# A change to a kernel

A Trainium2 kernel in raw Bass. Each change is traced through the code before it is run; then its result is given, and at the end why.

## The kernel

This version passes the check below. Parts that the changes do not touch are left out, as marked.

~~~python
import numpy as np
import concourse.bass as bass
from concourse import mybir
from contextlib import ExitStack
F32 = mybir.dt.float32
BF16 = mybir.dt.bfloat16
I32 = mybir.dt.int32
U8 = mybir.dt.uint8
ALU = mybir.AluOpType
ACT = mybir.ActivationFunctionType
AX = mybir.AxisListType
P = 128
D = 256
DE = 64
F = D + DE
GT = 1664
G = 8
RG = 8
OG = 4
PT = 2
BY_ROW = 32
SP_EACH = 6
ROW = 4 * D
XS = 5
IN_RING = 4
AT_ONCE = 6
EG = 3
RAW_EG = 2
AHEAD = 2
SPLIT = 3
LAG = 5
EPS_IN = 1e-5
EPS = 1e-6
def sizes(n_nodes, n_edges):
    nb = -(-n_nodes // P)
    per_load = max(k for k in range(1, 8) if nb % k == 0)
    return nb, (per_load, -(-n_edges // P)), -(-n_edges // (P * GT)) * GT
def build(nc, x, src, dst, edges, w_message, w_mlp, feature_params, row_params, out, NB, XB, T):
    NG = T // G
    RT = RG * G
    ROUNDS = NG // RG
    XB, real = XB
    ENDS = min(max(real - (NG - 1) * G, 1), G)
    NX = NB // XB
    RAWS = RG + RAW_EG
    FIRST = RG + EG
    LOOP = 3 * RG
    LOOPS = (NG - FIRST - 1) // LOOP
    MID = LOOPS * 3
    TAIL = NG - FIRST - MID * RG
    LATE = RG - TAIL
    SP_TILES = MID * RG // SP_EACH
    SP_FIRST = TAIL - 1
    def by_sp(h):
        return h % SP_EACH == SP_FIRST
    SP_AT = {h % RG: h for h in range(LOOP) if by_sp(h)}
    UNITS = []
    for n in range(NX):
        UNITS.append(("chunk", n))
        if n >= 3 and n % 2 == 1 and n < NX - 1:
            UNITS.append(("raw", sum(kind == "raw" for kind, _ in UNITS)))
    UNITS += [("raw", k) for k in range(sum(kind == "raw" for kind, _ in UNITS), RAWS)]
    EAGER = (1,)
    WIDE = max(XB, G)
    def buffer_of(n):
        return n if n < IN_RING else IN_RING + (n - IN_RING) % XS
    def use_of(n):
        return 1 if n < IN_RING else (n - IN_RING) // XS + 1
    USES = [sum(buffer_of(n) == s for n in range(NX)) for s in range(IN_RING + XS)]
    PAIRS = G // PT
    AT, VSEL, CLOSES, VISIT, W = G, G + 1, G + 2, G + 3, G + 4
    PARAMS = 16 * 5
    h_table = nc.dram_tensor("h_table", (NB * P, D), F32, kind="Internal").ap()
    dump = nc.dram_tensor("dump", (P, D), F32, kind="Internal").ap()
# ... lines 75 to 80 left out
    with ctx:
        def sb(name, shape, dt=F32):
            return ctx.enter_context(nc.sbuf_tensor(name, shape, dt))
        def bank(name, shape=(P, 512)):
            return ctx.enter_context(nc.psum_tensor(name, list(shape), F32))
        def sem(name):
            return ctx.enter_context(nc.semaphore(name))
        steer = sb("steer", [1, NG, W], I32)
        ring = sb("ring", [P, RT, F])
        ring_flat = ring[:, :, :].rearrange("p t f -> p (t f)")
        E_, D_, C_, B_, A_ = range(LAG)
        def in_ring(first, n):
            return [ring[:, first + k, 0:D] for k in range(n)]
        v_end, z_end, uT_end = (dict(zip((B_, A_), in_ring(k, 2))) for k in (0, 2, 4))
# ... lines 95 to 103 left out
        src_all = sb("src_all", [P, NG, G], I32)
        dst_f = sb("dst_f", [P, T])
        dst_rel = sb("dst_rel", [P, T + AHEAD * G])
        blk = sb("blk", [P, T + 1])
        xs_flat = sb("xs", [P, XS * XB * D + D])
        xs = xs_flat[:, 0:XS * XB * D].rearrange("p (s b d) -> p s b d", b=XB, d=D)
        h_end, x_end, hb_end = xs[:, 2, 0:LAG, :], xs[:, 3, 0:LAG, :], xs[:, 4, 0:LAG, :]
        extra = xs_flat[:, 0:EG * G * F].rearrange("p (t f) -> p t f", f=F)
        EARLY = 3
        early_rows = xs_flat[0:1, EG * G * F:EG * G * F + EARLY * len(SP_AT) * P].bitcast(I32)
        late_rows = xs_flat[0:1, RAW_EG * G * F:RAW_EG * G * F + (LOOPS - EARLY) * len(SP_AT) * P].bitcast(I32)
        src_bytes = sb("src_bytes", [P, SP_TILES], I32)
        def staged(n):
            if n >= IN_RING:
                return xs[:, (n - IN_RING) % XS, :, :]
            first = (RG - IN_RING + n) * G * F
            return ring_flat[:, first:first + XB * D].rearrange("p (b d) -> p b d", d=D)
        def raw_tile(n, j):
            return ring[:, n * G + j, :] if n < RG else extra[:, (n - RG) * G + j, :]
# ... lines 123 to 140 left out
        visit_sel = sb("visit_sel", [1, NB], I32)
        whole_f = sb("whole_f", [1, 4])
        whole = sb("whole", [1, 4], I32)
        spans = sb("spans", [P, NG])
        widest = sb("widest", [P, 1])
        highest = sb("highest", [P, 1])
        wrong = sb("wrong", [P, 2])
        n_wrong = sb("n_wrong", [P, 1])
        narrow = sb("narrow", [P, 1])
        ok = sb("ok", [P, 1])
        per_block = sb("per_block", [P, 1])
        ok_i = sb("ok_i", [P, 1], I32)
        opened_ok = sb("opened_ok", [1, NG])
        blk_sum = sb("blk_sum", [1, NG])
        at_f = sb("at_f", [1, NG])
        at_g = sb("at_g", [1, NG])
# ... lines 157 to 169 left out
        rows = sb("rows", [P, 3 * D])
        b2_row = rows[:, 2 * D:3 * D]
        S_cur = sb("S_cur", [P, F])
        ST = sb("ST", [P, 3, P])
# ... lines 174 to 236 left out
        raw_in = [sem(f"raw_in{k}") for k in range(RAWS)]
        raw_ready = sem("raw_ready")
        row_src_in = sem("row_src_in")
        src_shifted = sem("src_shifted")
        src_bytes_ready = sem("src_bytes_ready")
        rows_in = [sem(f"rows_in{c}") for c in range(2)]
        gathered = [sem(f"gathered{q}") for q in range(RG * PAIRS)]
        edges_in = [sem(f"edges_in{k}") for k in range(RG)]
        extra_in = [sem(f"extra_in{q}") for q in range(PAIRS)]
        extra_edges_in = [sem(f"extra_edges_in{e}") for e in range(EG)]
        group_free = sem("group_free")
        onehots = sem("onehots")
        close_ready = sem("close_ready")
# ... lines 250 to 269 left out
        STEPS = 10
# ... lines 271 to 289 left out
        engines = ExitStack()
        block = engines.enter_context(nc.Block())
        steer_flat = steer[:, :, :].rearrange("a g n -> a (g n)")
        def registers(eng, n):
            return [eng.alloc_register(f"number{i}_of_{n}") for i in range(n)]
        def numbers(eng, regs, table, start, *tops):
            eng.load(regs, table[0:1, bass.ds(start, len(regs))])
            return [eng.snap(r, min_val=0, max_val=tops[min(k, len(tops) - 1)]) for k, r in enumerate(regs)]
        def floored(eng, to, n):
            eng.reg_alu(to, n, 0, ALU.max)
            return eng.snap(to, min_val=0, max_val=NB - 1)
        @block.sync
        def _(sp):
            def load_x(n):
                sp.dma_start(staged(n), x_rows[:, n * XB:(n + 1) * XB, :]).then_inc(x_in[buffer_of(n)], 16)
            def load_edges(k, g, count):
                sp.wait_ge(group_free, count)
                sp.dma_start(ring[:, k * G:(k + 1) * G, D:F], edges[0, :, bass.ds(g * G, G), :]
                             ).then_inc(edges_in[k], 16)
            def load_extra_edges(e):
                sp.dma_start(extra[:, e * G:(e + 1) * G, D:F], edges[0, :, (RG + e) * G:(RG + e + 1) * G, :]
                             ).then_inc(extra_edges_in[e], 16)
            def load_src(semaphore, first, end):
                sp.dma_start(src_all[:, first:end, :].rearrange("p g j -> p (g j)"), src[0, :, first * G:end * G]
                             ).then_inc(semaphore, 16)
            def load_params():
                sp.dma_start(rows[:, :], row_params.partition_broadcast(P)).then_inc(params_in, 16)
                sp.dma_start(fp[:, :, :], feature_params).then_inc(params_in, 16)
                sp.dma_start(wl[:, :, :, :].rearrange("p l c n -> p (l c) n"),
                             w_mlp.rearrange("(k p) n -> p k n", p=P)).then_inc(params_in, 16)
                sp.dma_start(wm[:, 0:2, :], w_message[0:D, :].rearrange("(c p) n -> p c n", p=P)).then_inc(params_in, 16)
                sp.dma_start(wm[0:DE, 2, :], w_message[D:F, :]).then_inc(params_in, 16)
# ... lines 322 to 350 left out
            def copy_addresses(table, first, count):
                for n in range(count):
                    sp.dma_start(table[:, n * P:(n + 1) * P], src_bytes[:, first + n:first + n + 1],
                                 allow_slow_non_contiguous=True).then_inc(row_src_in, 16)
                sp.wait_ge(row_src_in, 16 * (first + count))
            copy_addresses(early_rows, 0, EARLY * len(SP_AT))
            row_regs = registers(nc.sync, BY_ROW)
            h_bytes = h_table.rearrange("r d -> (r d)").bitcast(U8)
            def load_rows(table, n, slot, landed, between):
                for c in range(P // BY_ROW):
                    nc.sync.load(row_regs, table[0:1, bass.ds(n * P + c * BY_ROW, BY_ROW)])
                    for q in range(BY_ROW):
                        at = bass.RuntimeValue.of_register_unchecked(row_regs[q], min_val=0, max_val=(NB * P - 1) * ROW)
                        lane_at = c * BY_ROW + q
                        sp.dma_start(ring[lane_at:lane_at + 1, slot, 0:D].bitcast(U8),
                                     h_bytes[bass.ds(at, ROW)].rearrange("(a n) -> a n", a=1)
                                     ).then_inc(landed, 16)
                    between(c)
            def middle_edges(o, h):
                g = o * LOOP + FIRST + h
                load_edges(h % RG, g, g + 1)
            def three_rounds(o, table, n):
                for q in range(len(SP_AT)):
                    h = q * SP_EACH + SP_FIRST
                    load_rows(table, n + q, h % RG * G + G - 1, rows_in[q % 2], lambda c: middle_edges(o, h + 1 + c))
                    for ahead in range(P // BY_ROW, SP_EACH):
                        middle_edges(o, h + 1 + ahead)
            for h in range(SP_FIRST + 1):
                load_edges(h, FIRST + h, RG + h + 1)
            with nc.Fori(0, EARLY, engines=[mybir.EngineType.SP], hint_back_edge=True) as o:
                three_rounds(o, early_rows, o * len(SP_AT))
            sp.wait_ge(group_free, RG + FIRST)
            copy_addresses(late_rows, EARLY * len(SP_AT), (LOOPS - EARLY) * len(SP_AT))
            with nc.Fori(EARLY, LOOPS, engines=[mybir.EngineType.SP], hint_back_edge=True) as o:
                three_rounds(o, late_rows, o * len(SP_AT) - EARLY * len(SP_AT))
            sp.dma_start(h_end, h_blocks[:, NB - LAG:NB, :]).then_inc(end_rows_in, 16)
            sp.dma_start(x_end, x_blocks[:, NB - LAG:NB, :]).then_inc(end_rows_in, 16)
            sp.wait_ge(tables, 1)
            passes = numbers(nc.sync, registers(nc.sync, 1), whole, 0, NB)[0]
# ... lines 390 to 395 left out
            for k, b in enumerate((E_, D_, C_, B_, A_)):
                sp.wait_ge(end_out, k + 1)
                sp.dma_start(out_blocks[:, NB - LAG + b, :], o_end[b]).then_inc(end_stored, 16)
            sp.wait_ge(out_stored, 16 * (NB + 1))
        @block.gpsimd
        def _(pool):
            nc.gpsimd.iota(iota_i[:, :], pattern=[[1, P]], base=0, channel_multiplier=0)
            nc.gpsimd.iota(lane_i[:, :], pattern=[[1, 1]], base=0, channel_multiplier=1)
            nc.gpsimd.iota(parity_i[:, :], pattern=[[1, NB]], base=0, channel_multiplier=0)
            nc.gpsimd.iota(block_start_i[:, :], pattern=[[P, NB]], base=0, channel_multiplier=0).then_inc(iotas, 1)
            def gather(g, k, rows, semaphores, count=G):
                for j in range(count):
                    nc.gpsimd.indirect_dma_start(
                        out=ring[:, k * G + j, 0:D], out_offset=None, in_=rows,
                        in_offset=bass.IndirectOffsetOnAxis(ap=src_all[:, g, j:j + 1], axis=0),
                    ).then_inc(semaphores[j // PT], 16)
            def gather_extra(e):
                staged_until = -1
                for j in range(e * G, (e + 1) * G):
                    s = ((j + 1) * F - 1) // (XB * D)
                    if s > staged_until:
                        pool.wait_ge(h_stored[IN_RING + s], 16 * USES[IN_RING + s])
                        staged_until = s
                    nc.gpsimd.indirect_dma_start(
                        out=extra[:, j, 0:D], out_offset=None, in_=x,
                        in_offset=bass.IndirectOffsetOnAxis(ap=src_all[:, RG + e, j % G:j % G + 1], axis=0),
                    ).then_inc(raw_in[RG + e], 16)
            def landed(k):
                return gathered[k * PAIRS:(k + 1) * PAIRS]
            pool.wait_ge(raw_src_in, 16)
            for k in range(RG):
                pool.wait_ge(group_free, k + 1)
                if k >= RG - IN_RING:
                    pool.wait_ge(h_stored[k - RG + IN_RING], 16)
# ... lines 430 to 435 left out
            for g in range(RAWS, FIRST):
                for j in range(G):
                    nc.gpsimd.indirect_dma_start(
                        out=extra[:, (g - RG) * G + j, 0:D], out_offset=None, in_=h_table,
                        in_offset=bass.IndirectOffsetOnAxis(ap=src_all[:, g, j:j + 1], axis=0),
                    ).then_inc(extra_in[j // PT], 16)
            for g in range(FIRST, NG):
                k = (g - FIRST) % RG
                pool.wait_ge(group_free, g + 1 - (EG if g < FIRST + RG else 0))
                by_row = by_sp(g - FIRST) and g < NG - TAIL
                gather(g, k, h_table, landed(k), ENDS if g == NG - 1 else G - 1 if by_row else G)
            pool.wait_ge(tables, 1)
            passes = numbers(nc.gpsimd, registers(nc.gpsimd, 1), whole, 0, NB)[0]
            with nc.gpsimd.If(passes > 1):
                with nc.gpsimd.Fori(1, passes) as p:
                    for g in range(NG):
                        freed = nc.gpsimd.compute_val(p * NG + g + 1 + LATE)
                        pool.wait_ge(src_in, 16)
                        pool.wait_ge(group_free, freed)
                        gather(g, g % RG, h_table, landed(g % RG))
                nc.gpsimd.nop()
        def acc_of(at):
            return acc_banks[:, bass.ds(at, 1), 0:F].rearrange("p a f -> p (a f)")
        def open_acc(at):
            return nc.tensor.matmul(acc_of(at), zero_w[:, :], zero_row[:, :], start=True, stop=True, skip_group_check=True)
        def layer_matmuls(layer, u, to):
            for c in range(2):
                for k in range(2):
                    mm = nc.tensor.matmul(to[:, c * P:(c + 1) * P], wl[:, layer, k, c * P:(c + 1) * P],
                                          u[:, k * P:(k + 1) * P], start=(k == 0), stop=(k == 1))
            return mm
        def transposed(z, to):
            for c in range(2):
                t = nc.tensor.transpose(to[:, c * P:(c + 1) * P], z[:, c * P:(c + 1) * P], ident[:, :])
            return t
        def aggregated(ST, to):
            for c in range(3):
                m = min(P, F - c * P)
                mm = nc.tensor.matmul(to, ST[0:m, c, :], wm[0:m, c, :], start=(c == 0), stop=(c == 2))
            return mm
        def last_layer(u, to):
            for k in range(2):
                mm = nc.tensor.matmul(to, u[:, k * P:(k + 1) * P], wl[:, 2, k, :], start=(k == 0), stop=(k == 1))
            return mm
        def sums_transposed():
            for c in range(3):
                m = min(P, F - c * P)
                t = nc.tensor.transpose(st_bank[0:m, c * P:(c + 1) * P], S_cur[:, c * P:c * P + m], ident[:, :])
            return t
        def pe_visit(pe, n, sel, close):
            pe.wait_ge(z_ready, n + 1)
            transposed(z, zT).then_inc(zT_done, 1)
# ... lines 488 to 547 left out
        def _(pe):
# ... lines 549 to 558 left out
            def group(p, i, k, fetched, tiles=G):
# ... lines 560 to 606 left out
                def tile(j):
                    at = steered[j]
                    return nc.tensor.matmul(acc_of(at), onehot[:, hot + j, :], rhs[:, slot * G + j, :],
                                            start=False, stop=True, skip_group_check=True)
                def close():
                    pe.wait_ge(close_ready, visit + 1)
                    at = steered[AT]
                    sel = steered[VSEL]
                    closing = rhs[:, bass.ds(at + slot * G, 1), :].rearrange("p a f -> p (a f)")
                    nc.tensor.matmul(acc_of(sel), close_hot[:, :], closing, start=False, stop=True,
                                     skip_group_check=True).then_inc(block_closed, 1)
                def up_to_last(first):
                    for j in range(first, tiles - 1):
                        rows_of(j)
                        tile(j)
                    rows_of(tiles - 1)
# ... lines 623 to 630 left out
                else:
                    up_to_last(0)
                    with nc.tensor.If(closes > 0):
# ... lines 634 to 636 left out
                        pe_visit(pe, visit, steered[VSEL], close)
                tile(tiles - 1).then_inc(group_free, 1)
            def close_pass():
                nc.tensor.matmul(acc_of(nc.s_assert_within(tail_sel, 0, 1)), zero_w[:, :], zero_row[:, :], start=False,
                                 stop=True, skip_group_check=True).then_inc(block_closed, 1)
            def end_pass(p):
                pe_visit(pe, nc.s_assert_within(p + tail, 0, NB - 1), nc.s_assert_within(tail_sel, 0, 1), close_pass)
# ... lines 644 to 661 left out
        def normalised_T(zT, uT):
            for c in range(2):
                op = nc.scalar.activation(uT[:, c * P:(c + 1) * P], zT[:, c * P:(c + 1) * P], ACT.Identity,
                                          scale=fp[:, 2, c:c + 1], bias=fp[:, 3, c:c + 1])
            return op
        def relu_of(layer, y, r):
            for c in range(2):
                op = nc.scalar.activation(r[:, c * P:(c + 1) * P], y[:, c * P:(c + 1) * P], ACT.Relu,
                                          bias=fp[:, layer, c:c + 1])
            return op
        def sums_copied(ST):
            nc.scalar.activation(ST[:, 0:2, :].rearrange("p c n -> p (c n)"), st_bank[:, 0:2 * P], ACT.Copy)
            return nc.scalar.activation(ST[0:DE, 2, :], st_bank[0:DE, 2 * P:3 * P], ACT.Copy)
        def act_visit(act, n, sel, load_at, late_at, store):
            act.wait_ge(moments_ready, n + 1)
            nc.scalar.activation(std[:, :], mv[:, :, 1], ACT.Sqrt, bias=eps[:, 0:1]).then_inc(std_ready, 1)
            act.dma_start(h_in[:, :], h_blocks[:, bass.ds(load_at, 1), :].rearrange("p b d -> p (b d)")).then_inc(h_in_in, 16)
            act.dma_start(h_late[:, :], h_blocks[:, bass.ds(late_at, 1), :].rearrange("p b d -> p (b d)")).then_inc(late_in, 16)
            act.dma_start(x_late[:, :], x_blocks[:, bass.ds(late_at, 1), :].rearrange("p b d -> p (b d)")).then_inc(late_in, 16)
            act.wait_ge(zT_done, n + 1)
            normalised_T(zT, uT).then_inc(u_in, 1)
            act.wait_ge(block_closed, n + 1)
            nc.scalar.activation(S_cur[:, :], acc_of(sel), ACT.Copy).then_inc(block_saved, 1)
            act.wait_ge(out_ready, n + 1)
            act.dma_start(store, o[:, :]).then_inc(out_stored, 16)
            for layer in (1, 0):
                act.wait_ge(y_ready[layer], n + 1)
                relu_of(layer, y[layer], r[layer]).then_inc(r_ready[layer], 1)
            act.wait_ge(st_done, n + 1)
            sums_copied(ST).then_inc(ST_ready, 1)
        def act_end(act, sel, store):
            def roots(count, first, n):
                act.wait_ge(end_moments, count)
                nc.scalar.activation(std_end[:, first:first + n], mv_end[:, first:first + n, 1], ACT.Sqrt,
                                     bias=eps[:, 0:1]).then_inc(end_std, 1)
            act.wait_ge(moments_ready, NB)
            nc.scalar.activation(std[:, :], mv[:, :, 1], ACT.Sqrt, bias=eps[:, 0:1]).then_inc(std_ready, 1)
            act.wait_ge(block_closed, NB)
            nc.scalar.activation(S_cur[:, :], acc_of(sel), ACT.Copy).then_inc(block_saved, 1)
            act.wait_ge(st_done, NB)
            sums_copied(ST_end).then_inc(ST_ready, 1)
            act.wait_ge(zT_done, NB)
            normalised_T(zT, uT).then_inc(u_in, 1)
            roots(1, 0, 1)
            act.wait_ge(out_ready, NB)
            act.dma_start(store, o[:, :]).then_inc(out_stored, 16)
            act.wait_ge(end_v, 1)
            act.wait_ge(y_ready[1], NB)
            relu_of(1, y[1], r[1]).then_inc(r_ready[1], 1)
            act.wait_ge(end_zT, 1)
            normalised_T(zT_end[B_], uT_end[B_]).then_inc(end_uT, 1)
            roots(2, 1, 2)
            act.wait_ge(y_ready[0], NB)
            relu_of(0, y[0], r[0]).then_inc(r_ready[0], 1)
            act.wait_ge(end_y0, 1)
            relu_of(0, y0_end[B_], r0_end[B_]).then_inc(end_r0, 1)
            act.wait_ge(end_zT, 2)
            normalised_T(zT_end[A_], uT_end[A_]).then_inc(end_uT, 1)
            act.wait_ge(end_y0, 2)
            relu_of(0, y0_end[A_], r0_end[A_]).then_inc(end_r0, 1)
            roots(3, 3, 1)
            for k, b in enumerate((C_, B_, A_)):
                act.wait_ge(end_y1, k + 1)
                relu_of(1, y1_end[b], r1_end[b]).then_inc(end_r1, 1)
            roots(4, 4, 3)
        @block.scalar
        def _(act):
            nc.scalar.preload_act_table(ACT.Sqrt)
            def x_root(u):
                wide = XB if UNITS[u][0] == "chunk" else G
                act.wait_ge(x_moments_ready, u + 1)
                nc.scalar.activation(x_std[:, u % 2, 0:wide], x_mv[:, u % 2, 0:wide, 1], ACT.Sqrt,
                                     bias=x_eps[:, 0:1]).then_inc(x_std_ready, 1)
            def x_to_h(u):
                kind, n = UNITS[u]
                act.wait_ge(x_norm_ready, u + 1)
                for k in range(XB if kind == "chunk" else G):
                    at = staged(n)[:, k, :] if kind == "chunk" else raw_tile(n, k)[:, 0:D]
                    op = nc.scalar.activation(at, at, ACT.Relu, scale=x_rstd[:, u % 2, k:k + 1], bias=x_shift[:, u % 2, k:k + 1])
                op.then_inc(h_ready if kind == "chunk" else raw_ready, 1)
            def blocks_of_tiles():
                act.wait_ge(lasts_ready, 1)
                nc.scalar.activation(blk[:, 1:T + 1], last_i[:, :], ACT.Copy).then_inc(blocks_ready, 1)
            def destinations():
                act.wait_ge(dst_in, 16)
                nc.scalar.activation(dst_f[:, :], dst_i[:, :], ACT.Copy).then_inc(dst_ready, 1)
            def upper_keys():
                act.wait_ge(rel_ready, 1)
                nc.scalar.activation(rel[:, :], rel[:, :], ACT.Relu, bias=highest[:, 0:1],
                                     accum_out=wrong[:, 0:1]).then_inc(wrong_ready, 1)
            def lower_keys():
                act.wait_ge(rel_ready, 2)
                nc.scalar.activation(below[:, :], below[:, :], ACT.Relu, scale=-1.0,
                                     accum_out=wrong[:, 1:2]).then_inc(wrong_ready, 1)
# ... lines 756 to 758 left out
            for u in range(1, len(UNITS)):
# ... lines 760 to 766 left out
                if u == len(UNITS) - 2:
                    act.wait_ge(params_in, PARAMS)
                    nc.scalar.activation(row_bank[:, :], rows[:, 0:2 * D], ACT.Copy).then_inc(rows_ready, 1)
            for s in range(IN_RING + XS):
                act.wait_ge(h_stored[s], 16 * USES[s])
# ... lines 772 to 774 left out
            act.dma_start(dump, o[:, :]).then_inc(out_stored, 16)
            x_to_h(len(UNITS) - 1)
            act.wait_ge(tables, 1)
            sel_reg = registers(nc.scalar, 1)
            def row(b):
                return out_blocks[:, bass.ds(b, 1), :].rearrange("p b d -> p (b d)")
            for n in range(LAG):
                sel = numbers(nc.scalar, sel_reg, visit_sel, n, 1)[0]
                act_visit(act, n, sel, max(n - 1, 0), max(n - 4, 0), dump)
            with nc.scalar.Fori(LAG, NB - 1) as n:
                sel = numbers(nc.scalar, sel_reg, visit_sel, n, 1)[0]
                act_visit(act, n, sel, n - 1, n - 4, row(n - LAG))
            sel = numbers(nc.scalar, sel_reg, visit_sel, NB - 1, 1)[0]
            act_end(act, sel, row(NB - 1 - LAG))
        def dve_visit(dve, n, close=None):
            def stepped(k):
                if isinstance(n, int):
                    dve.wait_ge(dve_step, n * STEPS + k)
                else:
                    steps = nc.vector.compute_val(n * STEPS + k)
                    dve.wait_ge(tables, 1)
                    dve.wait_ge(dve_step, steps)
            def step(ins):
                return ins.then_inc(dve_step, 1)
            dve.wait_ge(late_in, n * 32 + 32)
            dve.wait_ge(back_ready, n + 1)
            step(nc.vector.tensor_tensor(w0[:, :], back, h_late[:, :], ALU.add))
            dve.wait_ge(agg_ready, n + 1)
            dve.wait_ge(h_in_in, n * 16 + 16)
            step(nc.vector.scalar_tensor_tensor(v[:, :], agg, 0.0, h_in[:, :], ALU.max, ALU.add))
            stepped(1)
            step(nc.vector.tensor_tensor(w[:, :], w0[:, :], b2_row, ALU.add))
            stepped(2)
            step(nc.vector.bn_stats(stats[:, 0, :], v[:, :]))
            stepped(3)
            step(nc.vector.bn_stats(stats[:, 1, :], w[:, :]))
            step(nc.vector.tensor_tensor(xb[:, :], x_late[:, :], out_bias, ALU.add))
            stepped(4)
            nc.vector.bn_aggr(mv[:, 0, :], stats[:, 0, :])
            stepped(5)
            nc.vector.bn_aggr(mv[:, 1, :], stats[:, 1, :]).then_inc(moments_ready, 1)
            dve.wait_ge(r_ready[0], n + 1)
            dve.wait_ge(r_ready[1], n + 1)
            nc.vector.tensor_tensor(u2[:, :], u1[:, :], r[1], ALU.add).then_inc(u2_ready, 1)
            if close is not None:
                close()
            dve.wait_ge(u2_ready, n + 1)
            nc.vector.tensor_tensor(u1[:, :], uT[:, :], r[0], ALU.add)
            dve.wait_ge(moments_ready, n + 1)
            nc.vector.tensor_scalar(var[:, :], mv[:, :, 1], EPS, None, ALU.add)
            step(nc.vector.scalar_tensor_tensor(scaled[:, :], w[:, :], mv[:, 1, 0:1], out_scale, ALU.subtract, ALU.mult))
            dve.wait_ge(std_ready, n + 1)
            step(nc.vector.reciprocal(ry[:, :], std[:, :]))
            stepped(8)
            step(nc.vector.tensor_tensor(rt[:, :], ry[:, :], var[:, :], ALU.mult))
            stepped(9)
            step(nc.vector.scalar_tensor_tensor(ru[:, :], rt[:, :], -0.5, ry[:, :], ALU.mult, ALU.mult))
            stepped(10)
            nc.vector.scalar_tensor_tensor(rstd[:, :], ru[:, :], 1.5, ry[:, :], ALU.add, ALU.mult).then_inc(rstd_ready, 1)
            dve.wait_ge(rstd_ready, n + 1)
            nc.vector.tensor_scalar(z[:, :], v[:, :], mv[:, 0, 0:1], rstd[:, 0:1], ALU.subtract, ALU.mult).then_inc(z_ready, 1)
            dve.wait_ge(out_stored, n * 16 + 16)
            nc.vector.scalar_tensor_tensor(o[:, :], scaled[:, :], rstd[:, 1:2], xb[:, :], ALU.mult, ALU.add).then_inc(out_ready, 1)
        def dve_end(dve):
            steps = [0]
            def step(ins):
                steps[0] += 1
                ins.then_inc(end_step, 1)
                return steps[0]
            def need(count):
                dve.wait_ge(end_step, count)
            def moments(js):
                for j in js:
                    op = nc.vector.bn_aggr(mv_end[:, j, :], stats_end[:, j, :])
                op.then_inc(end_moments, 1)
            def roots(count, first, n, between=()):
                js = slice(first, first + n)
                dve.wait_ge(end_moments, count)
                step(nc.vector.tensor_scalar(var_end[:, js], mv_end[:, js, 1], EPS, None, ALU.add))
                dve.wait_ge(end_std, count)
                inverse_at = step(nc.vector.reciprocal(ry_end[:, js], std_end[:, js]))
                for j, b in between:
                    scale(j, b)
                need(inverse_at)
                need(step(nc.vector.tensor_tensor(rt_end[:, js], ry_end[:, js], var_end[:, js], ALU.mult)))
                need(step(nc.vector.scalar_tensor_tensor(ru_end[:, js], rt_end[:, js], -0.5, ry_end[:, js], ALU.mult, ALU.mult)))
                need(step(nc.vector.scalar_tensor_tensor(rstd_end[:, js], ru_end[:, js], 1.5, ry_end[:, js], ALU.add, ALU.mult)))
            def add_back(j, b):
                need(step(nc.vector.tensor_tensor(w_end[b], back_end[b], hb_end[:, b, :], ALU.add)))
                return step(nc.vector.bn_stats(stats_end[:, j, :], w_end[b]))
            def scale(j, b):
                return step(nc.vector.scalar_tensor_tensor(scaled_end[b], w_end[b], mv_end[:, j, 0:1], out_scale,
                                                           ALU.subtract, ALU.mult))
            def finish(j, b):
                nc.vector.scalar_tensor_tensor(o_end[b], scaled_end[b], rstd_end[:, j:j + 1], x_end[:, b, :],
                                               ALU.mult, ALU.add).then_inc(end_out, 1)
            def residual(j, b):
                dve.wait_ge(end_agg, 1 if b == B_ else 2)
                op = nc.vector.scalar_tensor_tensor(v_end[b], agg_end[b], 0.0, h_end[:, b, :], ALU.max, ALU.add)
                op.then_inc(end_v, 1)
                dve.wait_ge(end_v, 1 if b == B_ else 2)
                return step(nc.vector.bn_stats(stats_end[:, j, :], v_end[b]))
            def normalise(j, b):
                nc.vector.tensor_scalar(z_end[b], v_end[b], mv_end[:, j, 0:1], rstd_end[:, j:j + 1],
                                        ALU.subtract, ALU.mult).then_inc(end_z, 1)
            def first_layer(k, b):
                dve.wait_ge(end_r0, k)
                nc.vector.tensor_tensor(u1_end[b], uT_end[b], r0_end[b], ALU.add).then_inc(end_u1, 1)
            def second_layer(k, b):
                dve.wait_ge(end_r1, k)
                nc.vector.tensor_tensor(u2_end[b], u1_end[b], r1_end[b], ALU.add).then_inc(end_u2, 1)
# ... lines 886 to 931 left out
        def _(dve):
            done_steps = [0]
            def step(ins):
                done_steps[0] += 1
                ins.then_inc(setup_step, 1)
                dve.wait_ge(setup_step, done_steps[0])
# ... lines 938 to 973 left out
            def x_aggregate(u):
                dve.wait_ge(x_stats_ready, u + 1)
                if u >= 2:
                    dve.wait_ge(x_norm_ready, u - 1)
                for k in range(XB if UNITS[u][0] == "chunk" else G):
                    op = nc.vector.bn_aggr(x_mv[:, u % 2, k, :], x_stats[:, u % 2, k, :])
                op.then_inc(x_moments_ready, 1)
# ... lines 981 to 1002 left out
            def x_finish(u):
                x_aggregate(u)
                for k in range(5):
                    x_scale(u, k)
            def cast_iotas():
                dve.wait_ge(iotas, 1)
                nc.vector.tensor_copy(iota[:, :], iota_i[:, :])
                nc.vector.tensor_copy(block_start[:, :], block_start_i[:, :])
                nc.vector.tensor_scalar(parity_i[:, :], parity_i[:, :], 1, None, ALU.bitwise_and)
                step(nc.vector.tensor_copy(lane[:, :], lane_i[:, :]))
                nc.vector.tensor_copy(parity[:, :], parity_i[:, :])
                nc.vector.tensor_scalar(ident[:, :], iota[:, :], lane[:, 0:1], None, ALU.is_equal)
            def shift_lasts():
                dve.wait_ge(last_in, 16)
                nc.vector.tensor_scalar(last_i[:, :], last_i[:, :], P.bit_length() - 1, None, ALU.arith_shift_right).then_inc(lasts_ready, 1)
            def sum_blocks():
                dve.wait_ge(blocks_ready, 1)
                nc.vector.tensor_reduce(blk_sum[:, :], blk[0:1, 1:T + 1].rearrange("a (g q) -> a g q", q=G), AX.X, ALU.add)
            def check_upper():
                dve.wait_ge(dst_ready, 1)
                nc.vector.scalar_tensor_tensor(rel[:, :], blk[:, 1:T + 1], -float(P), dst_f[:, :], ALU.mult, ALU.add).then_inc(rel_ready, 1)
            def check_lower():
                nc.vector.scalar_tensor_tensor(below[:, :], blk[:, 0:T], -float(P), dst_f[:, :], ALU.mult, ALU.add).then_inc(rel_ready, 1)
                step(nc.vector.tensor_tensor(spans[:, :], blk[:, G:T + 1:G], blk[:, 0:T:G], ALU.subtract))
                step(nc.vector.tensor_reduce(widest[:, :], spans[:, :], AX.X, ALU.max))
                nc.vector.tensor_scalar(narrow[:, :], widest[:, :], 1.0, None, ALU.is_le)
            def relative_keys():
                dve.wait_ge(wrong_counted, 1)
                step(nc.vector.tensor_reduce(n_wrong[:, :], n_wrong_at, AX.X, ALU.add))
                step(nc.vector.tensor_scalar(ok[:, :], n_wrong[:, :], 0.0, narrow[:, 0:1], ALU.is_equal, ALU.mult))
                nc.vector.tensor_copy(ok_i[:, :], ok[:, :])
                step(nc.vector.tensor_scalar(per_block[:, :], ok[:, :], -float(P), None, ALU.mult))
                step(nc.vector.scalar_tensor_tensor(dst_rel[:, 0:T], blk[:, 1:T + 1], per_block[:, 0:1], dst_f[:, :], ALU.mult, ALU.add))
                nc.vector.tensor_scalar(dst_rel[:, T:T + AHEAD * G], dst_rel[:, 0:AHEAD * G], -float(P), None, ALU.add).then_inc(keys_ready, 1)
            opened = blk[0:1, 0:T:G]
            def column(at):
                return at.rearrange("a (g q) -> a g q", q=1)
            def closing_places():
                step(nc.vector.tensor_scalar(opened_ok[:, :], opened, ok[0:1, 0:1], None, ALU.mult))
                nc.vector.tensor_copy(steer[:, :, VISIT:VISIT + 1], column(opened_ok[:, :]))
                step(nc.vector.scalar_tensor_tensor(at_f[:, :], opened, float(G), blk_sum[:, :], ALU.mult, ALU.subtract))
                step(nc.vector.tensor_scalar(at_g[:, :], at_f[:, :], float(G), float(G - 1), ALU.add, ALU.min))
            def steering():
                nc.vector.tensor_scalar(steer[:, :, 0:G], last_i[0:1, :].rearrange("a (g q) -> a g q", q=G), 1, ok_i[0:1, 0:1], ALU.bitwise_and, ALU.bitwise_and)
                nc.vector.tensor_scalar(steer[:, :, AT:AT + 1], column(at_g[:, :]), ok[0:1, 0:1], 0.0, ALU.mult, ALU.max)
                nc.vector.tensor_scalar(steer[:, :, VSEL:VSEL + 1], steer[:, :, VISIT:VISIT + 1], 1, None, ALU.bitwise_and)
                nc.vector.scalar_tensor_tensor(steer[:, :, CLOSES:CLOSES + 1], column(blk[0:1, G:T + 1:G]), ok[0:1, 0:1],
                                               column(opened_ok[:, :]), ALU.mult, ALU.subtract)
                nc.vector.tensor_scalar(visit_sel[:, :], parity[:, :], ok[0:1, 0:1], None, ALU.mult)
                nc.vector.memset(whole_f[:, 3:4], 0.0)
                nc.vector.tensor_scalar(whole_f[:, 0:1], ok[0:1, :], -float(NB - 1), float(NB), ALU.mult, ALU.add)
                nc.vector.tensor_scalar(whole_f[:, 1:2], ok[0:1, :], float(NB - 1), None, ALU.mult)
                step(nc.vector.tensor_scalar(whole_f[:, 2:3], ok[0:1, :], float((NB - 1) % 2), None, ALU.mult))
                nc.vector.tensor_copy(whole[:, :], whole_f[:, :]).then_inc(tables, 1)
            def second_layer():
                dve.wait_ge(params_in, PARAMS)
                for k in range(2):
                    op = nc.vector.tensor_tensor(wl[:, 2, k, k * P:(k + 1) * P], wl[:, 2, k, k * P:(k + 1) * P], ident[:, :], ALU.add)
                op.then_inc(w2_ready, 1)
            def byte_addresses():
                dve.wait_ge(src_in, 16)
                nc.vector.tensor_scalar(src_bytes[:, :], src_all[:, FIRST + SP_FIRST:FIRST + MID * RG:SP_EACH, G - 1],
                                        (ROW - 1).bit_length(), None, ALU.logical_shift_left).then_inc(src_shifted, 1)
                dve.wait_ge(src_shifted, 1)
                nc.vector.tensor_scalar(src_bytes[:, :], src_bytes[:, :], 0, (NB * P - 1) * ROW, ALU.max, ALU.min).then_inc(src_bytes_ready, 1)
            def first_onehots(a):
                dve.wait_ge(keys_ready, 1)
                for j in range(a * G, (a + 1) * G):
                    op = nc.vector.tensor_scalar(onehot[:, j, :], iota[:, :], dst_rel[:, j:j + 1], None, ALU.is_equal)
                op.then_inc(onehots, 1)
# ... lines 1073 to 1086 left out
            dve.wait_ge(rows_ready, 1)
            whole_regs = registers(nc.vector, 2)
            visit_reg, tail_reg = nc.vector.alloc_register("visit"), nc.vector.alloc_register("tail")
            passes, tail = numbers(nc.vector, whole_regs, whole, 0, NB)
            tail = floored(nc.vector, tail_reg, whole_regs[1])
            regs = registers(nc.vector, W - AT)
            def group(p, i, k):
                g = i * RG + k
                at, _, closes, _ = numbers(nc.vector, regs, steer_flat, g * W + AT, G - 1, 1, T)
                visit = floored(nc.vector, visit_reg, regs[VISIT - AT])
                def close():
                    nc.vector.tensor_scalar(close_hot[:, :], iota[:, :],
                                            block_start[:, bass.ds(visit, 1)],
                                            dst_f[:, bass.ds(g * G + at, 1)],
                                            ALU.add, ALU.is_equal).then_inc(close_ready, 1)
                with nc.vector.If(closes > 0):
                    dve_visit(dve, visit, close)
                    nc.vector.nop()
                dve.wait_ge(group_free, p * NG + g + 1 + AHEAD + RG - OG)
                for j in range(G):
                    op = nc.vector.tensor_scalar(onehot[:, ((k + AHEAD) % OG) * G + j, :], iota[:, :],
                                                 dst_rel[:, bass.ds((g + AHEAD) * G + j, 1)], None, ALU.is_equal)
                op.then_inc(onehots, 1)
            with nc.Fori(0, ROUNDS, engines=[mybir.EngineType.DVE], hint_back_edge=True) as i:
                for k in range(RG):
                    group(0, i, k)
            dve.wait_ge(end_rows_in, 32)
            for b in range(LAG):
                nc.vector.tensor_tensor(hb_end[:, b, :], h_end[:, b, :], b2_row, ALU.add)
                op = nc.vector.tensor_tensor(x_end[:, b, :], x_end[:, b, :], rows[:, D:2 * D], ALU.add)
            op.then_inc(end_rows_ready, 1)
            with nc.vector.If(passes > 1):
                with nc.vector.Fori(1, passes) as p:
# ... lines 1120 to 1122 left out
                    dve.wait_ge(onehots, ends)
                    nc.vector.tensor_scalar(dst_rel[:, :], dst_rel[:, :], -float(P), None, ALU.add).then_inc(keys_ready, 1)
                    keys = nc.vector.compute_val(p + 1)
                    dve.wait_ge(tables, 1)
# ... lines 1127 to 1133 left out
        engines.close()
        nc.sync.wait_ge(end_stored, 16 * LAG)
def kernel(**inputs):
    import concourse.bacc as bacc
    from concourse.bass_utils import run_bass_kernel_spmd
    L = "L0_gnn_"
    a = {k: np.asarray(v) for k, v in inputs.items()}
    n_nodes, n_edges = a["x"].shape[0], a["src"].shape[0]
    NB, XB, T = sizes(n_nodes, n_edges)
    NG = T // GT
# ... lines 1144 to 1165 left out
    args = {n: nc.dram_tensor(n, v.shape, mybir.dt.from_np(v.dtype), kind="ExternalInput").ap() for n, v in arrays.items()}
    out = nc.dram_tensor("out", (NB * P, D), F32, kind="ExternalOutput").ap()
# ... lines 1168 to 1171 left out
~~~

## The check

Each version is built for the chip and then run in the instruction-level simulator with its race detector on. The run must end, and the outputs must be finite and agree with the reference within bounds. A version can fail by a data race, a semaphore race, a deadlock, NaN or inf, wrong values, a read of memory that it has not written, or a refusal by the build. The simulator fills memory that was never written with NaN and refuses most reads of bytes that still belong to an earlier tile.

## Change 1, to the kernel above

~~~diff
--- before.py
+++ after.py
@@ -29,6 +29,10 @@
 AHEAD = 2
 SPLIT = 3
 LAG = 5
+COPY_ROUNDS = 4
+COPIED = (1, 3, 5)
+ACT_FIRST = 11
+ACT_ROWS = 24
 EPS_IN = 1e-5
 EPS = 1e-6
 def sizes(n_nodes, n_edges):
@@ -54,6 +58,12 @@
     def by_sp(h):
         return h % SP_EACH == SP_FIRST
     SP_AT = {h % RG: h for h in range(LOOP) if by_sp(h)}
+    COPY_FROM = ROUNDS - COPY_ROUNDS
+    ACT_TILES = COPY_ROUNDS * len(COPIED)
+    ACT_VISITS = ACT_TILES * P // ACT_ROWS
+    ACT_END = ACT_FIRST + ACT_VISITS
+    def by_act(g):
+        return g >= COPY_FROM * RG + AHEAD and (g - AHEAD) % RG in COPIED
     UNITS = []
     for n in range(NX):
         UNITS.append(("chunk", n))
@@ -112,7 +122,9 @@
         EARLY = 3
         early_rows = xs_flat[0:1, EG * G * F:EG * G * F + EARLY * len(SP_AT) * P].bitcast(I32)
         late_rows = xs_flat[0:1, RAW_EG * G * F:RAW_EG * G * F + (LOOPS - EARLY) * len(SP_AT) * P].bitcast(I32)
-        src_bytes = sb("src_bytes", [P, SP_TILES], I32)
+        src_bytes = sb("src_bytes", [P, SP_TILES + ACT_TILES], I32)
+        act_rows = xs_flat[:, 0:ACT_TILES * D].rearrange("p (t d) -> p t d", d=D)
+        act_table = blk[0:1, 0:ACT_TILES * P].bitcast(I32)
         def staged(n):
             if n >= IN_RING:
                 return xs[:, (n - IN_RING) % XS, :, :]
@@ -147,6 +159,7 @@
         wrong = sb("wrong", [P, 2])
         n_wrong = sb("n_wrong", [P, 1])
         narrow = sb("narrow", [P, 1])
+        in_time = sb("in_time", [P, 1])
         ok = sb("ok", [P, 1])
         per_block = sb("per_block", [P, 1])
         ok_i = sb("ok_i", [P, 1], I32)
@@ -240,6 +253,9 @@
         src_shifted = sem("src_shifted")
         src_bytes_ready = sem("src_bytes_ready")
         rows_in = [sem(f"rows_in{c}") for c in range(2)]
+        act_table_in = sem("act_table_in")
+        early_table_in = sem("early_table_in")
+        act_rows_in = sem("act_rows_in")
         gathered = [sem(f"gathered{q}") for q in range(RG * PAIRS)]
         edges_in = [sem(f"edges_in{k}") for k in range(RG)]
         extra_in = [sem(f"extra_in{q}") for q in range(PAIRS)]
@@ -403,8 +419,8 @@
             nc.gpsimd.iota(lane_i[:, :], pattern=[[1, 1]], base=0, channel_multiplier=1)
             nc.gpsimd.iota(parity_i[:, :], pattern=[[1, NB]], base=0, channel_multiplier=0)
             nc.gpsimd.iota(block_start_i[:, :], pattern=[[P, NB]], base=0, channel_multiplier=0).then_inc(iotas, 1)
-            def gather(g, k, rows, semaphores, count=G):
-                for j in range(count):
+            def gather(g, k, rows, semaphores, count=G, first=0):
+                for j in range(first, count):
                     nc.gpsimd.indirect_dma_start(
                         out=ring[:, k * G + j, 0:D], out_offset=None, in_=rows,
                         in_offset=bass.IndirectOffsetOnAxis(ap=src_all[:, g, j:j + 1], axis=0),
@@ -443,7 +459,8 @@
                 k = (g - FIRST) % RG
                 pool.wait_ge(group_free, g + 1 - (EG if g < FIRST + RG else 0))
                 by_row = by_sp(g - FIRST) and g < NG - TAIL
-                gather(g, k, h_table, landed(k), ENDS if g == NG - 1 else G - 1 if by_row else G)
+                gather(g, k, h_table, landed(k), ENDS if g == NG - 1 else G - 1 if by_row else G,
+                       1 if by_act(g) else 0)
             pool.wait_ge(tables, 1)
             passes = numbers(nc.gpsimd, registers(nc.gpsimd, 1), whole, 0, NB)[0]
             with nc.gpsimd.If(passes > 1):
@@ -672,12 +689,14 @@
         def sums_copied(ST):
             nc.scalar.activation(ST[:, 0:2, :].rearrange("p c n -> p (c n)"), st_bank[:, 0:2 * P], ACT.Copy)
             return nc.scalar.activation(ST[0:DE, 2, :], st_bank[0:DE, 2 * P:3 * P], ACT.Copy)
-        def act_visit(act, n, sel, load_at, late_at, store):
+        def act_visit(act, n, sel, load_at, late_at, store, meanwhile=None):
             act.wait_ge(moments_ready, n + 1)
             nc.scalar.activation(std[:, :], mv[:, :, 1], ACT.Sqrt, bias=eps[:, 0:1]).then_inc(std_ready, 1)
             act.dma_start(h_in[:, :], h_blocks[:, bass.ds(load_at, 1), :].rearrange("p b d -> p (b d)")).then_inc(h_in_in, 16)
             act.dma_start(h_late[:, :], h_blocks[:, bass.ds(late_at, 1), :].rearrange("p b d -> p (b d)")).then_inc(late_in, 16)
             act.dma_start(x_late[:, :], x_blocks[:, bass.ds(late_at, 1), :].rearrange("p b d -> p (b d)")).then_inc(late_in, 16)
+            if meanwhile is not None:
+                meanwhile()
             act.wait_ge(zT_done, n + 1)
             normalised_T(zT, uT).then_inc(u_in, 1)
             act.wait_ge(block_closed, n + 1)
@@ -778,12 +797,48 @@
             sel_reg = registers(nc.scalar, 1)
             def row(b):
                 return out_blocks[:, bass.ds(b, 1), :].rearrange("p b d -> p (b d)")
+            def copy_addresses(landed):
+                act.wait_ge(src_bytes_ready, 1)
+                for t in range(ACT_TILES):
+                    act.dma_start(act_table[:, t * P:(t + 1) * P], src_bytes[:, SP_TILES + t:SP_TILES + t + 1],
+                                  allow_slow_non_contiguous=True).then_inc(landed, 16)
+            row_regs = registers(nc.scalar, ACT_ROWS)
+            h_bytes = h_table.rearrange("r d -> (r d)").bitcast(U8)
+            def load_rows(first):
+                nc.scalar.load(row_regs, act_table[:, first:first + ACT_ROWS])
+                for q in range(ACT_ROWS):
+                    at = bass.RuntimeValue.of_register_unchecked(row_regs[q], min_val=0, max_val=(NB * P - 1) * ROW)
+                    t, lane_at = divmod(first + q, P)
+                    act.dma_start(act_rows[lane_at:lane_at + 1, t, :].bitcast(U8),
+                                  h_bytes[bass.ds(at, ROW)].rearrange("(a n) -> a n", a=1)
+                                  ).then_inc(act_rows_in, 16)
+            early_end = numbers(nc.scalar, [nc.scalar.alloc_register("early")], whole, 3, 2)[0]
+            with nc.scalar.Fori(1, early_end):
+                copy_addresses(early_table_in)
+                act.wait_ge(early_table_in, 16 * ACT_TILES)
+                act.wait_ge(group_free, RG + FIRST)
+                for q in range(ACT_VISITS):
+                    load_rows(q * ACT_ROWS)
             for n in range(LAG):
                 sel = numbers(nc.scalar, sel_reg, visit_sel, n, 1)[0]
                 act_visit(act, n, sel, max(n - 1, 0), max(n - 4, 0), dump)
-            with nc.scalar.Fori(LAG, NB - 1) as n:
+            def visits(first, end):
+                with nc.scalar.Fori(first, end) as n:
+                    sel = numbers(nc.scalar, sel_reg, visit_sel, n, 1)[0]
+                    act_visit(act, n, sel, n - 1, n - 4, row(n - LAG))
+            visits(LAG, ACT_FIRST - 1)
+            for n in range(ACT_FIRST - 1, ACT_END):
+                def meanwhile():
+                    if n == ACT_FIRST - 1:
+                        copy_addresses(act_table_in)
+                        return
+                    if n == ACT_FIRST:
+                        act.wait_ge(act_table_in, 16 * ACT_TILES)
+                        act.wait_ge(group_free, RG + FIRST)
+                    load_rows((n - ACT_FIRST) * ACT_ROWS)
                 sel = numbers(nc.scalar, sel_reg, visit_sel, n, 1)[0]
-                act_visit(act, n, sel, n - 1, n - 4, row(n - LAG))
+                act_visit(act, n, sel, n - 1, n - 4, row(n - LAG), meanwhile)
+            visits(ACT_END, NB - 1)
             sel = numbers(nc.scalar, sel_reg, visit_sel, NB - 1, 1)[0]
             act_end(act, sel, row(NB - 1 - LAG))
         def dve_visit(dve, n, close=None):
@@ -1024,8 +1079,9 @@
             def check_lower():
                 nc.vector.scalar_tensor_tensor(below[:, :], blk[:, 0:T], -float(P), dst_f[:, :], ALU.mult, ALU.add).then_inc(rel_ready, 1)
                 step(nc.vector.tensor_tensor(spans[:, :], blk[:, G:T + 1:G], blk[:, 0:T:G], ALU.subtract))
+                nc.vector.tensor_scalar(in_time[:, :], blk[:, COPY_FROM * RG * G:COPY_FROM * RG * G + 1], float(ACT_END), None, ALU.is_ge)
                 step(nc.vector.tensor_reduce(widest[:, :], spans[:, :], AX.X, ALU.max))
-                nc.vector.tensor_scalar(narrow[:, :], widest[:, :], 1.0, None, ALU.is_le)
+                nc.vector.tensor_scalar(narrow[:, :], widest[:, :], 1.0, in_time[:, 0:1], ALU.is_le, ALU.mult)
             def relative_keys():
                 dve.wait_ge(wrong_counted, 1)
                 step(nc.vector.tensor_reduce(n_wrong[:, :], n_wrong_at, AX.X, ALU.add))
@@ -1049,7 +1105,7 @@
                 nc.vector.scalar_tensor_tensor(steer[:, :, CLOSES:CLOSES + 1], column(blk[0:1, G:T + 1:G]), ok[0:1, 0:1],
                                                column(opened_ok[:, :]), ALU.mult, ALU.subtract)
                 nc.vector.tensor_scalar(visit_sel[:, :], parity[:, :], ok[0:1, 0:1], None, ALU.mult)
-                nc.vector.memset(whole_f[:, 3:4], 0.0)
+                nc.vector.tensor_scalar(whole_f[:, 3:4], ok[0:1, :], -1.0, 2.0, ALU.mult, ALU.add)
                 nc.vector.tensor_scalar(whole_f[:, 0:1], ok[0:1, :], -float(NB - 1), float(NB), ALU.mult, ALU.add)
                 nc.vector.tensor_scalar(whole_f[:, 1:2], ok[0:1, :], float(NB - 1), None, ALU.mult)
                 step(nc.vector.tensor_scalar(whole_f[:, 2:3], ok[0:1, :], float((NB - 1) % 2), None, ALU.mult))
@@ -1061,8 +1117,13 @@
                 op.then_inc(w2_ready, 1)
             def byte_addresses():
                 dve.wait_ge(src_in, 16)
-                nc.vector.tensor_scalar(src_bytes[:, :], src_all[:, FIRST + SP_FIRST:FIRST + MID * RG:SP_EACH, G - 1],
-                                        (ROW - 1).bit_length(), None, ALU.logical_shift_left).then_inc(src_shifted, 1)
+                nc.vector.tensor_scalar(src_bytes[:, 0:SP_TILES], src_all[:, FIRST + SP_FIRST:FIRST + MID * RG:SP_EACH, G - 1],
+                                        (ROW - 1).bit_length(), None, ALU.logical_shift_left)
+                copied = slice(COPIED[0] + AHEAD, COPIED[-1] + AHEAD + 1, COPIED[1] - COPIED[0])
+                nc.vector.tensor_scalar(
+                    src_bytes[:, SP_TILES:].rearrange("p (r k) -> p r k", k=len(COPIED)),
+                    src_all[:, COPY_FROM * RG:NG, 0].rearrange("p (r k) -> p r k", k=RG)[:, :, copied],
+                    (ROW - 1).bit_length(), None, ALU.logical_shift_left).then_inc(src_shifted, 1)
                 dve.wait_ge(src_shifted, 1)
                 nc.vector.tensor_scalar(src_bytes[:, :], src_bytes[:, :], 0, (NB * P - 1) * ROW, ALU.max, ALU.min).then_inc(src_bytes_ready, 1)
             def first_onehots(a):
@@ -1090,7 +1151,7 @@
             passes, tail = numbers(nc.vector, whole_regs, whole, 0, NB)
             tail = floored(nc.vector, tail_reg, whole_regs[1])
             regs = registers(nc.vector, W - AT)
-            def group(p, i, k):
+            def group(p, i, k, copies=False):
                 g = i * RG + k
                 at, _, closes, _ = numbers(nc.vector, regs, steer_flat, g * W + AT, G - 1, 1, T)
                 visit = floored(nc.vector, visit_reg, regs[VISIT - AT])
@@ -1103,13 +1164,23 @@
                     dve_visit(dve, visit, close)
                     nc.vector.nop()
                 dve.wait_ge(group_free, p * NG + g + 1 + AHEAD + RG - OG)
+                if copies and k in COPIED:
+                    slot = (k + AHEAD - FIRST) % RG
+                    n = (i - COPY_FROM) * len(COPIED) + COPIED.index(k)
+                    nc.vector.tensor_copy(ring[:, slot * G, 0:D],
+                                          act_rows[:, bass.ds(n, 1), :].rearrange("p a d -> p (a d)")
+                                          ).then_inc(gathered[slot * PAIRS], 16)
                 for j in range(G):
                     op = nc.vector.tensor_scalar(onehot[:, ((k + AHEAD) % OG) * G + j, :], iota[:, :],
                                                  dst_rel[:, bass.ds((g + AHEAD) * G + j, 1)], None, ALU.is_equal)
                 op.then_inc(onehots, 1)
-            with nc.Fori(0, ROUNDS, engines=[mybir.EngineType.DVE], hint_back_edge=True) as i:
+            with nc.Fori(0, COPY_FROM, engines=[mybir.EngineType.DVE], hint_back_edge=True) as i:
                 for k in range(RG):
                     group(0, i, k)
+            dve.wait_ge(act_rows_in, 16 * P * ACT_TILES)
+            with nc.Fori(COPY_FROM, ROUNDS, engines=[mybir.EngineType.DVE], hint_back_edge=True) as i:
+                for k in range(RG):
+                    group(0, i, k, copies=True)
             dve.wait_ge(end_rows_in, 32)
             for b in range(LAG):
                 nc.vector.tensor_tensor(hb_end[:, b, :], h_end[:, b, :], b2_row, ALU.add)
~~~

### Trace

1. The hunks, in order:
- Constants COPY_ROUNDS=4, COPIED=(1,3,5), ACT_FIRST=11, ACT_ROWS=24.
- Derived COPY_FROM, ACT_TILES, ACT_VISITS, ACT_END and `by_act`.
- `src_bytes` grows by ACT_TILES columns; `act_rows` views `xs_flat` from 0; `act_table` views row 0 of `blk`.
- New `in_time` [P,1].
- New semaphores `act_table_in`, `early_table_in`, `act_rows_in`.
- Pool `gather` takes `first`; tile 0 is skipped where `by_act(g)`.
- `act_visit` takes `meanwhile`, called after its three loads.
- ACT gets `copy_addresses`, `load_rows`, a Fori(1, early_end), and visits 10..ACT_END-1 unrolled.
- `narrow` is multiplied by `in_time`; `whole_f[3]` becomes 2 - ok.
- `byte_addresses` writes two ranges.
- DVE `group` copies `act_rows` into `ring` and adds 16 to `gathered`; the round loop splits at COPY_FROM around a wait.

2. Sizes. `early_rows` ends at 7680+3·4·128=9216, and `xs` has 5·XB·256+256 floats, which for XB=7 is 9216, so XB=7 is needed. With T=1664, NG=208, ROUNDS=26, FIRST=11, LOOPS=196//24=8, TAIL=5, SP_FIRST=4, SP_TILES=32. Then COPY_FROM=22, ACT_TILES=12, ACT_VISITS=12·128/24=64 exactly, ACT_END=75. 64·24=1536 rows, all of the 12 tiles. T=1664 is assumed from GT; the inputs are not printed.

3. Does `act_rows` collide in `xs`? It spans floats 0..3071. `late_rows` starts at 5120, `early_rows` at 7680, `h_end` at 2·1792=3584, and `x_end` and `hb_end` lie higher. Only chunk slots 0 and 1 and `extra` overlap. ACT waits on `h_stored[s]` for every s before the visits. `extra` holds groups 8..10. `group_free` reaches 8 in setup (pool waits k+1 for k<8) and 9 when group 0 ends: group 11 takes slot 0 on count 9. So `act.wait_ge(group_free, RG + FIRST)`=19 means group 10 has issued its last matmul and it completed. PE matmuls complete in program order, so the earlier reads are finished too.

4. Does `act_table` overwrite live `blk`? It covers columns 0..1535 of partition 0. Printed readers are `sum_blocks`, the checks, `relative_keys`, `closing_places` and `steering`. The last feeds `whole` through `.then_inc(tables, 1)`, and a `step` wait stands just before that copy. ACT passes `act.wait_ge(tables, 1)` first. The new `in_time` reads column 22·64=1408 inside `check_lower`, earlier still. No later printed reader names `blk`.

5. Is the address table right? `copied`=slice(3,8,2) picks 3,5,7 of each row of 8 over groups 176..207: 12 columns matching (r 3). First is group 179, last 207. `load_rows(first)` uses `divmod(first + q, P)`, so visit 16 (first=120) splits as tile 0 lanes 120..127 and tile 1 lanes 0..15. Both shifts precede `src_shifted`, and the clamp covers all 44 columns. `copy_addresses` waits `src_bytes_ready`. Both tables wait 16·12=192, all the DMAs on that semaphore, so no partial count can satisfy the wait.

6. Does each skipped tile get a copy? `by_act`: g≥178 and (g-2)%8 in (1,3,5): 179,181,183,187,...,207, twelve. DVE at i=22,k=1 has g=177 and target 179, slot (1+2-11)%8=0; pool has (179-11)%8=0. k=3 gives slot 2, k=5 slot 4. Index n is 0,1,2 for i=22 and 11 at i=25,k=5 (group 207). SP fills tile G-1, so it never meets tile 0. Group 207 leaves pool range(1, ENDS), and DVE supplies the 16 that tile 0 used to give.

7. Is the ring tile free when DVE writes it? For target g+2 the preceding wait is `group_free` ≥ g+7, so group g-2 is complete; the slot's former owner is g-6. At g=177 the wait is 184, group 175 done, and the owner was 171. Closed by that wait.

8. Can the two sources of `gathered[slot * PAIRS]` confuse a wait? Pool adds 16 for tile 1, DVE adds 16 for tile 0, and the use still totals 32. Both start only after the former owner ended: pool waits g'+1, for 179 that is 180, group 171 done; DVE waits longer. PE's wait is in `rows_of`, left out, but the totals per use are as before. A DVE instruction adding 16 is unusual; the Trainium skill's overview gives steps of 16 for DMA and 1 for compute. Whether the builder enforces that is not shown. It remains a build risk.

9. Can DVE hang at `act_rows_in` ≥ 16·128·12=24576? With ok=1 each group closes at most one block, and `in_time` demands blk[1408] ≥ 75. Groups 0..175 hence hold visits 0..74. ACT visit n loads after `moments_ready` n+1 and before any further wait, so visit 74 issues rows 1512..1535 while DVE needs nothing more. ACT's visit 73 rest needs PE and DVE parts of visit 73 only; onehots exist up to group 177. Visit 11's wait for 19: with at most one close per group, visit 11 sits in group ≥ 11, so PE's group 10 does not depend on it. The count stays below the 32768 that `rows_in` already reaches (16 tiles·128·16).

10. What if `ok` is 0? `whole[3]`=2, one Fori trip loads everything before visits; pass 0 has no closes, so `group_free` reaches 19 unaided. Later unrolled visits load again, after DVE's pass-0 reads, ordered through `moments_ready`. Total 49152; nobody waits on the second half. Passes after 0 gather all eight tiles and call `group` without copies. The counts that are waited for are consistent.

11. What if `ok` is 1? `early_end`=1, Fori(1,1). A loop testing only at its end would run the body once and hold ACT at 19 before visit 0. Pool and DVE wrap `Fori(1, passes)` in `If(passes > 1)`, which raises the question. The printed lines do not define the entry test; a range of 1 to 1 means no trip. Left as a risk, not a finding.

12. Other neighbours. `in_time` is written before the `step` on `widest`, which is waited, then read by `narrow`. Immediate plus [P,1] scalar is the form `ok` uses. `whole_f[3]` had been a zero pad and `ok` is ready. `meanwhile` is called in its own iteration, so n is current. The unrolled range is 10..74, followed by visits(75, NB-1); `visits(LAG, 10)` covers 5..9, with no gap. SBUF growth is under 100 bytes per partition. DVE's `tensor_copy` is SBUF to SBUF, [128,256] both sides, the fp32 type unchanged.

13. Weighing. No printed line yields a race, lost row or wrong count. The riskiest new access is the DMA into `act_rows` over `extra`, closed by `act.wait_ge(group_free, RG + FIRST)`. The remaining risks are the zero-trip Fori, the engine increment of 16, and left-out lines. The forecast is a pass.

Verdict before the run: it passes the check (chance of passing: 77 in 100).

### Result

The version deadlocked.

~~~text
DeadlockException: Deadlock detected!
simulate(): machine quiescent with 10 timeline(s) still parked — deadlock:
  Core 0: PE waits for DVE, DVE waits for ACT, ACT waits for PE.
  The program has branches, so an instruction said to be still to come may never run.
  Core 0: PE is stuck at I-13400 (Matmult, kernel.py:486): z_ready (Sem220) is 0 and must be >= 1. DVE I-26952 (TensorScalarPtr, kernel.py:890) adds 1 on each pass of its loop, and DVE is stuck in that loop at I-27279; 25 more instructions would add to it.
  Core 0: DVE is stuck at I-27279 (Reciprocal, kernel.py:882): std_ready (Sem219) is 0 and must be >= 1. ACT I-22110 (Activation, kernel.py:694) would add 1, but comes 1604 instructions after I-20504, where ACT is stuck; 72 more instructions would add to it.
  Core 0: ACT is stuck at I-20504 (TensorLoad, kernel.py:808): group_free (Sem207) is 10 and must be >= 19. PE I-13446 (Matmult, kernel.py:626) would add 1, but comes 24 instructions after I-13400, where PE is stuck; 45 more instructions would add to it.
  Core 0: SP is stuck at I-159 (DMACopy, kernel.py:323): group_free (Sem207) is 10 and must be >= 11. PE I-13446 (Matmult, kernel.py:626) would add 1, but comes 24 instructions after I-13400, where PE is stuck; 45 more instructions would add to it.
  Core 0: PL is stuck at I-2457 (RegisterMove, j
~~~

## Why change 1 failed

Another version passed the same check. Against the failing version:

~~~diff
--- before.py
+++ after.py
@@ -424,7 +424,7 @@
                     nc.gpsimd.indirect_dma_start(
                         out=ring[:, k * G + j, 0:D], out_offset=None, in_=rows,
                         in_offset=bass.IndirectOffsetOnAxis(ap=src_all[:, g, j:j + 1], axis=0),
-                    ).then_inc(semaphores[j // PT], 16)
+                    ).then_inc(semaphores[j // PT], 16 * (1 + first) if j == first else 16)
             def gather_extra(e):
                 staged_until = -1
                 for j in range(e * G, (e + 1) * G):
@@ -813,7 +813,7 @@
                                   h_bytes[bass.ds(at, ROW)].rearrange("(a n) -> a n", a=1)
                                   ).then_inc(act_rows_in, 16)
             early_end = numbers(nc.scalar, [nc.scalar.alloc_register("early")], whole, 3, 2)[0]
-            with nc.scalar.Fori(1, early_end):
+            with nc.scalar.If(early_end > 1):
                 copy_addresses(early_table_in)
                 act.wait_ge(early_table_in, 16 * ACT_TILES)
                 act.wait_ge(group_free, RG + FIRST)
@@ -1169,7 +1169,7 @@
                     n = (i - COPY_FROM) * len(COPIED) + COPIED.index(k)
                     nc.vector.tensor_copy(ring[:, slot * G, 0:D],
                                           act_rows[:, bass.ds(n, 1), :].rearrange("p a d -> p (a d)")
-                                          ).then_inc(gathered[slot * PAIRS], 16)
+                                          )
                 for j in range(G):
                     op = nc.vector.tensor_scalar(onehot[:, ((k + AHEAD) % OG) * G + j, :], iota[:, :],
                                                  dst_rel[:, bass.ds((g + AHEAD) * G + j, 1)], None, ALU.is_equal)
~~~

The test data gives `ok`=1: PE waits for `z_ready` >= 1 inside a visit, and `closes` is scaled by `ok`. Then `whole_f[3]` = 2 - 1 = 1, and the loop is `with nc.scalar.Fori(1, early_end):` with equal bounds. Its body was nevertheless entered. ACT is parked on the `TensorLoad` of `nc.scalar.load(row_regs, ...)`, waiting for `group_free` >= 19. Visit 0's `Sqrt` lies 1604 instructions ahead, which fits the body's 64·(1+24)=1600.

Setup supplies 8 counts, so `group_free`=10 means that groups 0 and 1 are done, while 19 needs group 10. PE is in a later group's visit and waits for DVE's `z`. DVE waits for `std_ready`, which ACT gives only after the body. The cycle is closed; SP and Pool are parked too.

The deciding rule comes from the message together with the code: this `Fori` does not skip its body when the range is empty.

The repair `with nc.scalar.If(early_end > 1):` branches round the body, which is a cure. The passing version also drops the DVE increment of 16 and lets Pool's first DMA of a copied group add 32 instead; ACT is stuck ahead of its first visit, so those lines play no part in this deadlock. The same wait for 19 inside visit 11 is harmless, because with at most one close per group that visit comes after group 10.

A chip executing the same emitted loop should hang as well, since the waits themselves are cyclic. That was not run.

The trace in hindsight. Step 11 went wrong. It described the exact failure, "run the body once and hold ACT at 19 before visit 0", and then closed it with "a range of 1 to 1 means no trip", a rule that no printed line states. The printed code pointed the other way: Pool guards `Fori(1, passes)` with `nc.gpsimd.If(passes > 1)`, and DVE does the same with `nc.vector.If(passes > 1)`. Those guards would be superfluous if an empty range were skipped, and they protect the passing kernel. Among the printed lines, `early_end` was the only runtime loop end without such a guard.

Step 10 treated only `ok`=0, where no visit closes in pass 0 and the wait is satisfiable. Step 13 named an access as riskiest, while the fault lay in the `Fori` that it listed among the remaining risks. The increment of 16 on a DVE copy, raised in step 8 as a build risk, was not refused by the build. The run stopped before reaching that copy, and the passing version no longer has the increment, so neither run shows whether it works.

To carry over. When a change adds a `Fori` whose runtime end can equal its start, look for the `If` that the older loops of this kind carry. Without it, trace the body as executed once and test every wait in it against the work that comes only afterwards.
